# A change to a kernel

A Trainium2 kernel in raw Bass. Each change is traced through the code before it is run; then its result is given, and at the end why.

## The inputs

From the reference program:

~~~python
kernel_name = 'mk_rec_standalone_d1_rec_r8_ede5ce'
_drawn_inputs = setup_inputs
def setup_inputs(seed: int=0):
    np.random.seed(seed)
    _w = jnp.asarray
    def _rec_inputs():
        import jax
        import jax.numpy as jnp
        _rk = jax.random.key(seed)
        r_mask = jax.random.randint(jax.random.fold_in(_rk, 1), (512, 200), 0, 2, jnp.int32)
        return r_mask
    r_mask = _rec_inputs()
    def _L0_rec_setup():
        import jax, jax.numpy as jnp
        import numpy as np
        B, S, D = (512, 200, 64)
        POS_DIM = 2
        H1, H2 = (80, 40)
        NEG_INF = -1000000000.0
        key = jax.random.key(seed)
        ks = jax.random.split(key, 12)
        scale = lambda fan_in: 1.0 / np.sqrt(fan_in)
        return {'sequence_emb': jax.random.normal(ks[0], (B, S, D), dtype=jnp.float32), 'target_emb': jax.random.normal(ks[1], (B, D), dtype=jnp.float32), 'mask': jax.random.randint(ks[2], (B, S), 0, 2, dtype=jnp.int32), 'pos_emb': jax.random.normal(ks[3], (S, POS_DIM), dtype=jnp.float32) * 0.02, 'proj_w': jax.random.normal(ks[4], (D + POS_DIM, D), dtype=jnp.float32) * scale(D + POS_DIM), 'proj_b': jnp.zeros((D,), dtype=jnp.float32), 'w1': jax.random.normal(ks[5], (4 * D, H1), dtype=jnp.float32) * scale(4 * D), 'b1': jnp.zeros((H1,), dtype=jnp.float32), 'w2': jax.random.normal(ks[6], (H1, H2), dtype=jnp.float32) * scale(H1), 'b2': jnp.zeros((H2,), dtype=jnp.float32), 'w3': jax.random.normal(ks[7], (H2, 1), dtype=jnp.float32) * scale(H2), 'b3': jnp.zeros((1,), dtype=jnp.float32)}
    _L0_rec_all = _L0_rec_setup()
    _L0_rec_in = {k: v for k, v in _L0_rec_all.items() if k in ('sequence_emb', 'target_emb', 'pos_emb', 'proj_w', 'proj_b', 'w1', 'b1', 'w2', 'b2', 'w3', 'b3')}
    del _L0_rec_all
    return {'r_mask': r_mask, 'L0_rec_sequence_emb': _L0_rec_in['sequence_emb'], 'L0_rec_target_emb': _L0_rec_in['target_emb'], 'L0_rec_pos_emb': _L0_rec_in['pos_emb'], 'L0_rec_proj_w': _L0_rec_in['proj_w'], 'L0_rec_proj_b': _L0_rec_in['proj_b'], 'L0_rec_w1': _L0_rec_in['w1'], 'L0_rec_b1': _L0_rec_in['b1'], 'L0_rec_w2': _L0_rec_in['w2'], 'L0_rec_b2': _L0_rec_in['b2'], 'L0_rec_w3': _L0_rec_in['w3'], 'L0_rec_b3': _L0_rec_in['b3']}
def setup_inputs(seed=0):
    import zlib
    import numpy as np
    out = dict(_drawn_inputs(seed))
    spreads = {'L0_rec_proj_b': (0.0, 2.0), 'L0_rec_b1': (0.0, 2.0), 'L0_rec_b2': (0.0, 2.0)}
    factors = {'L0_rec_pos_emb': 64.0}
    for name, (base, spread) in spreads.items():
        noise = np.random.default_rng([zlib.crc32(name.encode()), seed]).standard_normal(out[name].shape)
        drawn = base * np.exp(spread * noise) if base else spread * noise
        out[name] = jnp.asarray(drawn.astype(out[name].dtype))
    for name, factor in factors.items():
        out[name] = (out[name] * factor).astype(out[name].dtype)
    return out
~~~

## The kernel

This version passes the check below. Parts that the changes do not touch are left out, as marked.

~~~python
import concourse.bass as bass
from concourse import mybir
from contextlib import ExitStack
def din_attention_program(nc, r_mask, seq, target, pos_emb, proj_w, proj_b, w1, b1, w2, b2, w3, b3, out):
    fp32 = mybir.dt.float32
    i32 = mybir.dt.int32
    ALU = mybir.AluOpType
    ACT = mybir.ActivationFunctionType
    AX = mybir.AxisListType
    B, S, D = seq.shape
    H1, H2 = w2.shape
    POS = pos_emb.shape[1]
    P = 128
    Q = B // P
    NP = S // 2
    NQ = S // 4
    NGRP = S // 8
    BLK = 16
    NBLK = -(-S // BLK)
    TILE = 32
    NT = P // TILE
    PPT = BLK // 2 // NT
    SQ = B // TILE
    HALF = 64
    HB = H1 - HALF
    SHARED = NBLK - 3
    KEPT = {SHARED: 2, SHARED + 1: 1, SHARED + 2: 1}
    MOST = Q - min(KEPT.values())
    NEG_INF = -1000000000.0
    LOWEST = -3.0e38
    NX, NZA, NZB, NG, NE, RING, SQRING = 8, 4, 2, 12, 3, 2, 4
    def steps_of(c):
        return min(BLK, S - c * BLK)
    def pairs_of(c):
        return steps_of(c) // 2
    def last_pair(c):
        return (c * BLK + steps_of(c)) // 2 - 1
    def block_of_last_group(g):
        c = g * 8 // BLK
        return c if 0 <= g < NGRP and 4 * g + 3 == last_pair(c) else None
    L2_LAG, L3_LAG, ST_LAG = 1, 2, 3
    seq_v = seq.rearrange("(q p) s d -> p q s d", p=P)
    seq_sq = seq.rearrange("(r k) (m i) (h d) -> i h r k m d", r=TILE, i=2, h=2)
# ... lines 44 to 47 left out
    with ctx:
        ctx.enter_context(nc.allow_non_contiguous_dma(reason="squares of 32 features, small vectors, the position table"))
        def sb(name, shape, dt=fp32):
            return ctx.enter_context(nc.sbuf_tensor(name, shape, dt))
        def ps(name, n=512):
            return ctx.enter_context(nc.psum_tensor(name, [P, n], fp32))
        def sem(name):
            return ctx.enter_context(nc.semaphore(name))
        seq_sb = [sb(f"seq_sb{r}", [P, Q, BLK, D]) for r in range(RING)]
        squares = [sb(f"squares{r}", [P, SQ, 4, TILE]) for r in range(SQRING)]
# ... lines 58 to 62 left out
        proj_b2 = sb("proj_b2", [P, 1])
# ... lines 64 to 67 left out
        w2_raw = sb("w2_raw", [H1, H2])
        w2_two = sb("w2_two", [P, H2])
        b2_2 = sb("b2_2", [P, 1])
        w3_2 = sb("w3_2", [P, 1])
        b3_sb = sb("b3_sb", [P, 1])
        ident = sb("ident", [P, P])
# ... lines 74 to 80 left out
        P_t = sb("P_t", [D, S])
        P_pair = sb("P_pair", [P, NP])
        UA = sb("UA", [P, 512])
        UB = sb("UB", [P, 512])
        b1_2 = sb("b1_2", [P, 2])
        VA = sb("VA", [P, S])
        VB = sb("VB", [P, NGRP])
        w2s = sb("w2s", [H1, 2, HALF])
        w2A = sb("w2A", [P, HALF])
        w2B = sb("w2B", [P, 2, HALF])
        repeat = sb("repeat", [H1, 8, HB])
        parity = sb("parity", [P, 2, 1])
        w3s = sb("w3s", [P, PPT, TILE])
# ... lines 94 to 99 left out
        G = [sb(f"G{r}", [P, 512]) for r in range(NG)]
# ... lines 101 to 103 left out
        E = [sb(f"E{r}", [P, Q, BLK + 1]) for r in range(NE)]
# ... lines 105 to 110 left out
        pB = ps("pB")
        pT = ps("pT")
        pL2 = [ps(f"pL2{i}") for i in range(4)]
        def bank3(c):
            return pB if c < NBLK - 1 else pL2[0]
        def bank_st(c):
            return pB if c < NBLK - 1 else pL2[1]
        sums = {NBLK - 2: pL2[2], NBLK - 1: pL2[3]}
        s_seq = [sem(f"seq_loaded{r}") for r in range(RING)]
        s_sq = [sem(f"squares_loaded{r}") for r in range(SQRING)]
        s_first = [sem(f"first_quads_loaded{u}") for u in range(4)]
# ... lines 122 to 125 left out
        s_pb = sem("projection_bias_loaded")
        s_small = sem("first_biases_loaded")
        s_w2 = sem("w2_loaded")
        s_late = sem("w3_and_biases_loaded")
        s_mask = sem("mask_loaded")
        s_zero = sem("columns_cleared")
        s_set = sem("gpsimd_setup")
        s_pset = sem("tensor_setup")
        s_vset = sem("vector_setup")
        s_aset = sem("scalar_setup")
# ... lines 136 to 140 left out
        s_zb = sem("targets_added_last_units")
# ... lines 142 to 144 left out
        s_g = sem("hidden2_done")
# ... lines 146 to 149 left out
        s_soft = sem("softmax_step")
# ... lines 151 to 159 left out
        s_fin = sem("final_step")
        s_out = sem("output_stored")
        SOFT, PART = 4, 5
        TGT_T, W_SET, P_SET, W2_SET, W3_SET, BIAS_SET = range(1, 7)
        TGT_TR, T_MM, P_MM, U_MM, V_MM, B1_MM, W2_MM, SUM_MM = range(1, 9)
        N_W1, N_SMALL, N_W2, N_LATE = 2, 2, 3, 5
        shared_bank = {SHARED: pT, SHARED + 1: pA[:, 0:512], SHARED + 2: pA[:, 512:1024]}
        def exp_v(c):
            w, k = steps_of(c) + 1, Q - KEPT[c]
            return shared_bank[c][:, 0:k * w].rearrange("p (q x) -> p q x", q=k)
        def part_v(c):
            k = Q - KEPT[c]
            return shared_bank[c][:, 256:256 + k * (D + 1)].rearrange("p (q d) -> p q d", q=k)
        def products_v(c):
            n, k = steps_of(c), Q - KEPT[c]
            return mix_v[c - NBLK + 2][:, 0:k * n * D].rearrange("p (q s d) -> p q s d", q=k, s=n)
        block = ctx.enter_context(nc.Block())
        def pairs_major(g):
            return squares[g][:, :, :, :].rearrange("p k m d -> p (k m d)").rearrange("p (m k d) -> p m k d", m=4, k=SQ)
        def load_first(queue, g, j, m):
            i, h = divmod(j, 2)
            queue.dma_start(pairs_major(g)[j * TILE:(j + 1) * TILE, m, :, :],
                            seq_sq[i, h, :, :, 4 * g + m, :]).then_inc(s_first[2 * g + m // 2], 16)
        def load_squares(queue, g, j):
            i, h = divmod(j, 2)
            queue.dma_start(squares[g % SQRING][j * TILE:(j + 1) * TILE, :, :, :],
                            seq_sq[i, h, :, :, 4 * g:4 * g + 4, :]).then_inc(s_sq[g % SQRING], 16)
        @block.sync
        def _(sp):
            sp.dma_start(tgt_sb[:, :, :], tgt_v).then_inc(s_tgt, 16)
            sp.dma_start(proj_t2[:, :, :], proj_w[0:D, :].unsqueeze(1).to_broadcast([D, 2, D])).then_inc(s_proj, 16)
            sp.dma_start(w1_sb[0:D, :, :], w1.rearrange("(n d) h -> d n h", d=D)).then_inc(s_w1, 16)
            for j in range(2):
                for m in range(2):
                    load_first(sp, 0, j, m)
            for g, m0 in ((0, 2), (1, 0), (1, 2)):
                for j in range(4):
                    for m in (m0, m0 + 1):
                        load_first(sp, g, j, m)
            for g in range(2, NGRP):
                if g >= SQRING:
                    sp.wait_ge(s_x1, 2 * (g - SQRING) + 2)
                for j in range(4):
                    load_squares(sp, g, j)
# ... lines 204 to 222 left out
        def _(act):
            act.dma_start(proj_p2[:, :, :], proj_w[D:D + POS, :].unsqueeze(1).to_broadcast([POS, 2, D]))\
               .then_inc(s_pos, 16)
            act.dma_start(pos_t[:, :], pos_emb.rearrange("s j -> j s")).then_inc(s_pos, 16)
            act.dma_start(w1_sb[D:2 * D, :, :], w1.rearrange("(n d) h -> d n h", d=D)).then_inc(s_w1, 16)
            act.wait_ge(s_set, 1)
            nc.scalar.activation(first_act[:, :], ones[:, :], ACT.Tanh)
            for j in range(2, 4):
                for m in range(2):
                    load_first(act, 0, j, m)
            act.wait_ge(s_pset, T_MM)
            nc.scalar.activation(T2[:, :], pT[:, :], ACT.Copy).then_inc(s_aset, 1)
            act.wait_ge(s_pset, U_MM)
            nc.scalar.activation(UA[:, :], pL2[0][:, :], ACT.Copy).then_inc(s_aset, 1)
            nc.scalar.activation(UB[:, :], pB[:, :], ACT.Copy).then_inc(s_aset, 1)
            act.wait_ge(s_pset, B1_MM)
            nc.scalar.activation(b1_2[:, :], pL2[2][:, 64:66], ACT.Copy, scale=0.5).then_inc(s_aset, 1)
            act.wait_ge(s_aset, 4)
            for h in range(2):
                half = slice(h * HALF, (h + 1) * HALF)
                nc.scalar.activation(VA[half, 0:S - 2 * h], pL2[1][half, 2 * h:S], ACT.Identity, scale=0.5,
                                     bias=b1_2[half, 0:1])
            nc.scalar.activation(VB[:, :], pL2[2][:, 0:NGRP], ACT.Identity, scale=0.5, bias=b1_2[:, 1:2])\
              .then_inc(s_aset, 1)
            def first_units(u):
                act.wait_ge(s_za, u + 1)
                if u == 0:
                    act.wait_ge(s_aset, 5)
                for i in range(2):
                    h = HidA[u % NZA][:, i, :]
                    last = nc.scalar.activation(h, h, ACT.Tanh, scale=0.5, bias=VA[:, 4 * u + i:4 * u + i + 1])
                last.then_inc(s_ha, 1)
            def second_layer(p):
                act.wait_ge(s_l2, p // 4 + 1)
                if p >= NG:
                    act.wait_ge(s_l3, (p - NG) * 2 // BLK + 1)
                if p == 0:
                    act.wait_ge(s_vset, BIAS_SET)
                nc.scalar.activation(G[p % NG][:, :], pL2[p % 4][:, :], ACT.Tanh, scale=0.5, bias=bias2[:, 0:1])\
                  .then_inc(s_g, 1)
            def copy_rows(c):
                act.wait_ge(s_l3, c + 1)
                if c >= 2:
                    act.wait_ge(s_st, c - 1)
                nc.scalar.activation(rows[c % 2][:, :].rearrange("p (r k) -> p r k", k=SQ),
                                     bank3(c)[:, :].rearrange("p (k r) -> p r k", r=TILE), ACT.Identity,
                                     bias=bias3[:, 0:1]).then_inc(s_rows, 1)
            def exponentials(c):
                act.wait_ge(s_soft, SOFT * c + 3)
                w = steps_of(c) + 1
                k = KEPT.get(c, Q)
                if k < Q:
                    if c > SHARED:
                        act.wait_ge(s_za, NQ)
                    nc.scalar.activation(exp_v(c), shifted[c % 2][:, k:Q, 0:w], ACT.Exp).then_inc(s_exp_v, 1)
                if c >= NE:
                    act.wait_ge(s_sum, c - NE + 1)
                nc.scalar.activation(E[c % NE][:, 0:k, 0:w], shifted[c % 2][:, 0:k, 0:w], ACT.Exp).then_inc(s_exp, 1)
            for n in range(NGRP + L2_LAG):
                g = n - L2_LAG
                if 0 <= g < NGRP:
                    act.wait_ge(s_zb, g + 1)
                    nc.scalar.activation(HidB[g % NZB][:, :], HidB[g % NZB][:, :], ACT.Tanh, scale=0.5,
                                         bias=VB[:, g:g + 1]).then_inc(s_hb, 1)
                if n < NGRP:
                    first_units(2 * n)
                c = block_of_last_group(n - L3_LAG)
                if c is not None and c < NBLK - 2:
                    copy_rows(c)
                c = block_of_last_group(n - ST_LAG)
                if c is not None and c < NBLK - 2:
                    exponentials(c)
                if 0 <= g < NGRP:
                    for j in range(4):
                        second_layer(4 * g + j)
# ... lines 298 to 304 left out
        def _(pe):
            def warm(count, bank=pA[:, 512:1024]):
                for _ in range(count):
                    nc.tensor.matmul(bank[:, 0:P], ident[:, :], ident[:, :], start=True, stop=True)
# ... lines 309 to 323 left out
            def setup_layer1_bias():
                pe.wait_ge(s_small, 16 * N_SMALL)
                nc.tensor.matmul(pL2[2][:, 64:65], b1_a[:, :, :].rearrange("k a m -> k (a m)"), ones[0:1, :],
                                 start=True, stop=True)
                nc.tensor.matmul(pL2[2][:, 65:66], b1_b[:, :, :].rearrange("k a m -> k (a m)"), ones[0:1, :],
                                 start=True, stop=True).then_inc(s_pset, 1)
            def wB_2d(n):
                return wB[:, n, :, :].rearrange("k a m -> k (a m)")
            def setup_biases():
                pe.wait_ge(s_vset, P_SET)
                nc.tensor.matmul(pL2[1][:, 0:S], w_tgt2[0:D, :], P_t[:, :], start=True, stop=True)
                for j in range(4):
                    last = nc.tensor.matmul(pL2[2][32 * j:32 * j + 32, 0:NGRP], wB_2d(2), P_pair[:, j:NP:4],
                                            start=True, stop=True)
                last.then_inc(s_pset, 1)
            def setup_targets():
                pe.wait_ge(s_vset, W_SET)
                pe.wait_ge(s_aset, 1)
                nc.tensor.matmul(pL2[0][:, :], w_tgt2[0:D, :], T2[0:D, :], start=True, stop=True)
                nc.tensor.matmul(pB[:, :], w_tgt2[D:2 * D, :], T2[D:2 * D, :], start=True, stop=True)\
                  .then_inc(s_pset, 1)
            def setup_layer2():
                pe.wait_ge(s_aset, 5)
                pe.wait_ge(s_set, 3)
                pe.wait_ge(s_w2, 16 * N_W2)
                nc.tensor.matmul(pL2[2][:, 0:H2], repeat[HALF:H1, :, :].rearrange("k a m -> k (a m)"),
                                 w2_raw[HALF:H1, :], start=True, stop=True).then_inc(s_pset, 1)
                pe.wait_ge(s_vset, W3_SET)
                nc.tensor.matmul(pL2[1][:, 0:1], w2s[:, :, :].rearrange("k a m -> k (a m)"), ones[0:H1, :],
                                 start=True, stop=True)
                nc.tensor.matmul(pL2[1][:, 8:9], w3s[0:H2, 0, 0:1].to_broadcast([H2, P]), ones[0:H2, :],
                                 start=True, stop=True).then_inc(s_pset, 1)
            def x1(p):
                return X1[p // 4 % 2][:, p % 4, :]
            def x2(p):
                return X2[p % NX][:, :]
            def layer1_first(u):
                pe.wait_ge(s_x2, 2 * u + 2)
                if u >= 1:
                    pe.wait_ge(s_za, u)
                for w, x in ((w_seq[:, 0:HALF], x1), (w1_sb[:, 3, 0:HALF], x2)):
                    for k in range(2):
                        for i in range(2):
                            half = slice(i * D, (i + 1) * D)
                            last = nc.tensor.matmul(pA[k * HALF:(k + 1) * HALF, i * 512:(i + 1) * 512], w[half, :],
                                                    x(2 * u + k)[half, :], start=(x is x1), stop=(x is x2))
                last.then_inc(s_l1a, 1)
            def layer1_last(g):
                if g >= 1:
                    pe.wait_ge(s_zb, g)
                for n, x in ((0, x1), (1, x2)):
                    for j in range(4):
                        last = nc.tensor.matmul(pB[32 * j:32 * j + 32, :], wB_2d(n), x(4 * g + j),
                                                start=(n == 0), stop=(n == 1))
                last.then_inc(s_l1b, 1)
            def layer2_first(g):
                if g >= 1:
                    pe.wait_ge(s_g, 4 * g)
                else:
                    pe.wait_ge(s_vset, BIAS_SET)
                for k in range(2):
                    u = 2 * g + k
                    pe.wait_ge(s_ha, u + 1)
                    for i in range(2):
                        for r in range(2):
                            half = slice(r * HALF, (r + 1) * HALF)
                            nc.tensor.matmul(pL2[2 * k + r][i * HALF:(i + 1) * HALF, :], w2A[half, :],
                                             HidA[u % NZA][half, i, :], start=True, stop=False)
            def layer2_last(g):
                pe.wait_ge(s_hb, g + 1)
                for j in range(4):
                    quarter = slice(32 * j, 32 * j + 32)
                    last = nc.tensor.matmul(pL2[j][:, :], w2B[quarter, :, :].rearrange("k a m -> k (a m)"),
                                            HidB[g % NZB][quarter, :], start=False, stop=True)
                last.then_inc(s_l2, 1)
            def layer3(c, groups):
                pe.wait_ge(s_zb, groups)
                if 0 < c < NBLK - 1:
                    pe.wait_ge(s_soft, SOFT * c)
                pe.wait_ge(s_g, last_pair(c) + 1)
                per = pairs_of(c) // NT
                for k in range(per):
                    for j in range(NT):
                        p = c * BLK // 2 + j * per + k
                        last = nc.tensor.matmul(bank3(c)[j * TILE:(j + 1) * TILE, :], w3s[:, k, :], G[p % NG][:, :],
                                                start=(k == 0), stop=(k == per - 1))
                last.then_inc(s_l3, 1)
            def transpose_scores(c, groups):
                pe.wait_ge(s_zb, groups)
                if c > 0:
                    pe.wait_ge(s_soft, SOFT * c)
                pe.wait_ge(s_rows, c + 1)
                for q in range(Q):
                    last = nc.tensor.transpose(bank_st(c)[:, q * P:(q + 1) * P], rows[c % 2][:, q * P:(q + 1) * P],
                                               ident[:, :])
                last.then_inc(s_st, 1)
            setup_targets()
            setup_biases()
            setup_layer1_bias()
            warm(8)
            def add_products(c, part):
                n, k = steps_of(c) // 2, Q - KEPT[c]
                pe.wait_ge(s_prod, 2 * (c - SHARED - 1) + part + 1)
                for x in range(n):
                    last = nc.tensor.matmul(sums[c][:, 0:k * D].rearrange("p (q d) -> p q d", q=k), ident[:, :],
                                            products_v(c)[:, :, part * n + x, :], start=(part == 0 and x == 0),
                                            stop=(part == 1 and x == n - 1))
                if part == 1:
                    last.then_inc(s_added, 1)
            for n in range(NGRP + L2_LAG):
                if n < NGRP:
                    layer1_first(2 * n)
                if n == 0:
                    setup_layer2()
                    warm(5, pL2[3])
                    pe.wait_ge(s_aset, 3)
                c = block_of_last_group(n - ST_LAG)
                if c is not None:
                    transpose_scores(c, n)
                c = block_of_last_group(n - L3_LAG)
                if c is not None and n < NGRP:
                    layer3(c, n)
                g = n - L2_LAG
                if 0 <= g < NGRP:
                    layer2_first(g)
                if n < NGRP:
                    layer1_first(2 * n + 1)
                if 0 <= g < NGRP:
                    layer2_last(g)
                if n < NGRP:
                    c = block_of_last_group(n - L3_LAG)
                    if c is not None:
                        pe.wait_ge(s_rows, c + 1)
                    c = block_of_last_group(n - ST_LAG)
                    if c is not None:
                        pe.wait_ge(s_soft, SOFT * (c + 1))
                    layer1_last(n)
            layer3(NBLK - 2, NGRP)
            layer3(NBLK - 1, NGRP)
            transpose_scores(NBLK - 2, NGRP)
            transpose_scores(NBLK - 1, NGRP)
            for c in (NBLK - 2, NBLK - 1):
                for part in range(2):
                    add_products(c, part)
        @block.gpsimd
        def _(pool):
# ... lines 470 to 483 left out
            for h in range(2):
                pool.dma_start(b2_2[h * HALF:h * HALF + H2, :], b2.rearrange("(h a) -> h a", a=1)).then_inc(s_late, 16)
                pool.dma_start(w3_2[h * HALF:h * HALF + H2, :], w3).then_inc(s_late, 16)
            pool.dma_start(b3_sb[:, :], b3.rearrange("(a b) -> a b", a=1).to_broadcast([P, 1])).then_inc(s_late, 16)
            pool.wait_ge(s_set, 2)
            nc.gpsimd.tensor_copy(repeat[HALF:H1, :, :], ident[HALF:H1, HALF:H1].unsqueeze(1).to_broadcast([HB, 8, HB]))\
              .then_inc(s_set, 1)
            pool.wait_ge(s_set, 3)
            for r in range(2):
                nc.gpsimd.memset(masked[r][:, :, 1:BLK + 1], NEG_INF).then_inc(s_fill, 1)
            nc.gpsimd.memset(acc[:, :, :], 0.0).then_inc(s_tree, 1)
            steps = 1
            for c in range(NBLK):
# ... lines 497 to 524 left out
        def _(dve):
            nc.vector.memset(b2_2[:, :], 0.0)
            nc.vector.memset(w3_2[:, :], 0.0).then_inc(s_zero, 1)
            nc.vector.memset(wB[:, :, :, :], 0.0).then_inc(s_zero, 1)
            nc.vector.memset(w2s[:, :, :], 0.0)
            nc.vector.memset(w2A[:, :], 0.0)
            nc.vector.memset(w2B[:, :, :], 0.0)
            nc.vector.memset(w3s[:, :, :], 0.0)
            nc.vector.memset(masked[0][:, :, 0:1], LOWEST)
            def transpose_quad(u):
                g, k = divmod(u, 2)
                if g < 2:
                    dve.wait_ge(s_first[u], 16 * 8)
                    source = pairs_major(g)[:, 2 * k:2 * k + 2, :, :]
                else:
                    dve.wait_ge(s_sq[g % SQRING], 64 * ((g - 2) // SQRING + 1))
                    dve.wait_ge(s_l1b, g - 1)
                    source = squares[g % SQRING][:, :, 2 * k:2 * k + 2, :].rearrange("p k m d -> p m k d")
                nc.vector.transpose(X1[g % 2][:, 2 * k:2 * k + 2, :], source).then_inc(s_x1, 1)
            def products(u):
                dve.wait_ge(s_x1, u + 1)
                for p in (2 * u, 2 * u + 1):
                    if p >= NX:
                        dve.wait_ge(s_l1b, (p - NX) // 4 + 1)
                    nc.vector.scalar_tensor_tensor(out=X2[p % NX][:, :], in0=pT[:, :], scalar=P_pair[:, p:p + 1],
                                                   in1=X1[p // 4 % 2][:, p % 4, :], op0=ALU.add, op1=ALU.mult)\
                      .then_inc(s_x2, 1)
            dve.wait_ge(s_pset, TGT_TR)
            nc.vector.tensor_copy(tgt_t[:, :].rearrange("d (k r) -> d k r", r=TILE),
                                  pA[0:D, 0:512].rearrange("d (r k) -> d k r", k=SQ)).then_inc(s_vset, 1)
            dve.wait_ge(s_w1, 16 * N_W1)
            for h, n, h0, h1 in ((0, 2, 0, HALF), (1, 8, HALF, H1)):
                half = slice(h * D, (h + 1) * D)
                nc.vector.tensor_tensor(w_tgt2[half, :].rearrange("p (n h) -> p n h", n=n),
# ... lines 559 to 562 left out
            for h in range(2):
# ... lines 564 to 567 left out
                last = nc.vector.tensor_tensor(wB[half, 2, h, :], w1_sb[half, 0, HALF:H1], w1_sb[half, 2, HALF:H1],
                                               ALU.add)
            last.then_inc(s_vset, 1)
            dve.wait_ge(s_pset, P_MM)
            dve.wait_ge(s_pb, 16 * 2)
            nc.vector.tensor_scalar(P_t[:, :], pL2[3][0:D, 0:S], proj_b2[0:D, 0:1], None, ALU.add)
            for h in range(2):
                half = slice(h * D, (h + 1) * D)
                last = nc.vector.tensor_scalar(P_pair[half, :], pL2[3][half, h:S:2], proj_b2[half, 0:1], None, ALU.add)
            last.then_inc(s_vset, 1)
            def layer2_inputs():
                dve.wait_ge(s_w2, 16 * N_W2)
                nc.vector.tensor_scalar(w2A[:, 0:H2], w2_two[:, :], 0.5, None, ALU.mult)
                for i in range(2):
                    last = nc.vector.tensor_scalar(w2s[:, i, 0:H2], w2_raw[:, :], 0.5, None, ALU.mult)
                last.then_inc(s_vset, 1)
                dve.wait_ge(s_late, 16 * N_LATE)
                flat = w3s[:, :, :].rearrange("p k c -> p (k c)")
                for i in range(2):
                    half = slice(i * HALF, i * HALF + H2)
                    last = nc.vector.tensor_scalar(flat[half, i::TILE + 2],
                                                   w3_2[half, :].to_broadcast([H2, PPT]), 0.5, None, ALU.mult)
                last.then_inc(s_vset, 1)
            transpose_quad(0)
            dve.wait_ge(s_vset, P_SET)
            dve.wait_ge(s_aset, 1)
            products(0)
            layer2_inputs()
            transpose_quad(1)
            products(1)
            def layer2_weights():
                dve.wait_ge(s_set, 2)
                nc.vector.tensor_reduce(parity[:, :, :], ident[:, :].rearrange("p (j i h) -> p i j h", j=4, i=2), AX.XY,
                                        ALU.add).then_inc(s_zero, 1)
                dve.wait_ge(s_zero, 3)
                dve.wait_ge(s_pset, W2_MM)
                for i in range(2):
                    nc.vector.tensor_scalar(w2B[:, i, 0:H2], pL2[2][:, 0:H2], parity[:, i, :], 0.5, ALU.mult, ALU.mult)
                dve.wait_ge(s_pset, SUM_MM)
                nc.vector.tensor_scalar(bias2[:, :], pL2[1][:, 0:1], b2_2[:, 0:1], 0.5, ALU.add, ALU.mult)
                nc.vector.tensor_tensor(bias3[:, :], pL2[1][:, 8:9], b3_sb[:, :], ALU.add).then_inc(s_vset, 1)
# ... lines 609 to 626 left out
            def last_products(c):
                n, q0 = steps_of(c), KEPT[c]
                k = Q - q0
                dve.wait_ge(s_exp_v, c - SHARED + 1)
                dve.wait_ge(s_seq[c % RING], 16 * (c // RING + 1))
                if c == SHARED + 1:
                    dve.wait_ge(s_part, PART)
                for part in range(2):
                    x = slice(part * n // 2, (part + 1) * n // 2)
                    nc.vector.tensor_tensor(products_v(c)[:, :, x, :], seq_sb[c % RING][:, q0:Q, x, :],
                                            exp_v(c)[:, :, 1 + x.start:1 + x.stop].unsqueeze(3)
                                            .to_broadcast([P, k, n // 2, D]), ALU.mult).then_inc(s_prod, 1)
# ... lines 639 to 658 left out
            def softmax_step(c):
                n = steps_of(c)
                x = n // NT
                scores = bank_st(c)[:, :].rearrange("p (q j x) -> p q j x", q=Q, j=NT)[:, :, :, 0:x]
                new_max = bank_st(c)[:, :].rearrange("p (q x) -> p q x", q=Q)[:, :, TILE - 1:TILE]
                dve.wait_ge(s_st, c + 1)
                dve.wait_ge(s_fill, c + 1)
                if c == 0:
                    dve.wait_ge(s_mask, 16)
                nc.vector.copy_predicated(
                    masked[c % 2][:, :, 1:n + 1].rearrange("p q (j x) -> p q j x", j=NT),
                    mask_i[:, :, c * BLK:c * BLK + n].rearrange("p q (j x) -> p q j x", j=NT),
                    scores).then_inc(s_soft, 1)
                dve.wait_ge(s_soft, SOFT * c + 1)
                nc.vector.tensor_reduce(new_max, masked[c % 2][:, :, 0:n + 1], AX.X, ALU.max).then_inc(s_soft, 1)
                dve.wait_ge(s_soft, SOFT * c + 2)
                if c >= 2:
                    dve.wait_ge(s_exp, c - 1)
                nc.vector.tensor_tensor(shifted[c % 2][:, :, 0:n + 1], masked[c % 2][:, :, 0:n + 1],
                                        new_max.to_broadcast([P, Q, n + 1]), ALU.subtract).then_inc(s_soft, 1)
                nc.vector.tensor_copy(masked[(c + 1) % 2][:, :, 0:1], new_max).then_inc(s_soft, 1)
            def targets_first(u):
                dve.wait_ge(s_l1a, u + 1)
                if u >= NZA:
                    dve.wait_ge(s_l2, (u - NZA) // 2 + 1)
                nc.vector.tensor_tensor(HidA[u % NZA][:, :, :], pA[:, :].rearrange("p (i b) -> p i b", i=2),
                                        UA[:, :].unsqueeze(1).to_broadcast([P, 2, 512]), ALU.add).then_inc(s_za, 1)
            def targets_last(g):
                dve.wait_ge(s_l1b, g + 1)
                if g >= NZB:
                    dve.wait_ge(s_l2, g - NZB + 1)
                nc.vector.tensor_tensor(HidB[g % NZB][:, :], pB[:, :], UB[:, :], ALU.add).then_inc(s_zb, 1)
            dve.wait_ge(s_aset, 3)
            targets_first(0)
            for n in range(NGRP):
                if 0 <= n - 1 < NGRP:
                    targets_last(n - 1)
                if n + 1 < NGRP:
                    transpose_quad(2 * n + 2)
                if 0 < n < NGRP:
                    targets_first(2 * n)
                c = block_of_last_group(n - ST_LAG)
                if c is not None:
                    softmax_step(c)
                if n + 1 < NGRP:
                    products(2 * n + 2)
                    transpose_quad(2 * n + 3)
                if n < NGRP:
                    targets_first(2 * n + 1)
                if n == 0:
                    layer2_weights()
# ... lines 710 to 725 left out
_INS = ['r_mask', 'L0_rec_sequence_emb', 'L0_rec_target_emb', 'L0_rec_pos_emb', 'L0_rec_proj_w', 'L0_rec_proj_b',
        'L0_rec_w1', 'L0_rec_b1', 'L0_rec_w2', 'L0_rec_b2', 'L0_rec_w3', 'L0_rec_b3']
def kernel(**inputs):
# ... lines 729 to 734 left out
    for name in _INS:
        a = _np.ascontiguousarray(inputs[name])
        arrays[f"in_{name}"] = a
        args.append(nc.dram_tensor(f"in_{name}", a.shape, _mybir.dt.from_np(a.dtype), kind="ExternalInput").ap())
    b, _, d = inputs['L0_rec_sequence_emb'].shape
    out = nc.dram_tensor("out_dram", (b, d), _mybir.dt.float32, kind="ExternalOutput").ap()
# ... lines 741 to 744 left out
~~~

## The check

Each version is built for the chip and then run in the instruction-level simulator with its race detector on. The run must end, and the outputs must be finite and agree with the reference within bounds. A version can fail by a data race, a semaphore race, a deadlock, NaN or inf, wrong values, a read of memory that it has not written, or a refusal by the build. The simulator fills memory that was never written with NaN and refuses most reads of bytes that still belong to an earlier tile.

## Change 1, to the kernel above

~~~diff
--- before.py
+++ after.py
@@ -114,7 +114,7 @@
         def bank3(c):
             return pB if c < NBLK - 1 else pL2[0]
         def bank_st(c):
-            return pB if c < NBLK - 1 else pL2[1]
+            return pL2[0] if c < NBLK - 2 else pB if c == NBLK - 2 else pL2[1]
         sums = {NBLK - 2: pL2[2], NBLK - 1: pL2[3]}
         s_seq = [sem(f"seq_loaded{r}") for r in range(RING)]
         s_sq = [sem(f"squares_loaded{r}") for r in range(SQRING)]
@@ -160,7 +160,9 @@
         s_fin = sem("final_step")
         s_out = sem("output_stored")
         SOFT, PART = 4, 5
-        TGT_T, W_SET, P_SET, W2_SET, W3_SET, BIAS_SET = range(1, 7)
+        TGT_T, W_SET, BIAS_SET = range(1, 4)
+        T_SET, P_SET, UA_SET, UB_SET, B1_SET, V_SET = range(1, 7)
+        IDENT_SET, CLEAR_SET, REPEAT_SET, W2_SET, W3_SET = 2, 3, 4, 7, 9
         TGT_TR, T_MM, P_MM, U_MM, V_MM, B1_MM, W2_MM, SUM_MM = range(1, 9)
         N_W1, N_SMALL, N_W2, N_LATE = 2, 2, 3, 5
         shared_bank = {SHARED: pT, SHARED + 1: pA[:, 0:512], SHARED + 2: pA[:, 512:1024]}
@@ -174,12 +176,14 @@
             n, k = steps_of(c), Q - KEPT[c]
             return mix_v[c - NBLK + 2][:, 0:k * n * D].rearrange("p (q s d) -> p q s d", q=k, s=n)
         block = ctx.enter_context(nc.Block())
-        def pairs_major(g):
-            return squares[g][:, :, :, :].rearrange("p k m d -> p (k m d)").rearrange("p (m k d) -> p m k d", m=4, k=SQ)
-        def load_first(queue, g, j, m):
+        def quads_major(g):
+            return squares[g][:, :, :, :].rearrange("p k m d -> p (k m d)")\
+                .rearrange("p (a k m d) -> p a k m d", a=2, k=SQ, m=2)
+        def load_first(queue, u, j):
             i, h = divmod(j, 2)
-            queue.dma_start(pairs_major(g)[j * TILE:(j + 1) * TILE, m, :, :],
-                            seq_sq[i, h, :, :, 4 * g + m, :]).then_inc(s_first[2 * g + m // 2], 16)
+            g, a = divmod(u, 2)
+            queue.dma_start(quads_major(g)[j * TILE:(j + 1) * TILE, a, :, :, :],
+                            seq_sq[i, h, :, :, 2 * u:2 * u + 2, :]).then_inc(s_first[u], 16)
         def load_squares(queue, g, j):
             i, h = divmod(j, 2)
             queue.dma_start(squares[g % SQRING][j * TILE:(j + 1) * TILE, :, :, :],
@@ -189,13 +193,9 @@
             sp.dma_start(tgt_sb[:, :, :], tgt_v).then_inc(s_tgt, 16)
             sp.dma_start(proj_t2[:, :, :], proj_w[0:D, :].unsqueeze(1).to_broadcast([D, 2, D])).then_inc(s_proj, 16)
             sp.dma_start(w1_sb[0:D, :, :], w1.rearrange("(n d) h -> d n h", d=D)).then_inc(s_w1, 16)
-            for j in range(2):
-                for m in range(2):
-                    load_first(sp, 0, j, m)
-            for g, m0 in ((0, 2), (1, 0), (1, 2)):
-                for j in range(4):
-                    for m in (m0, m0 + 1):
-                        load_first(sp, g, j, m)
+            for u, squares_of_it in ((0, 2), (1, 3), (2, 4)):
+                for j in range(squares_of_it):
+                    load_first(sp, u, j)
             for g in range(2, NGRP):
                 if g >= SQRING:
                     sp.wait_ge(s_x1, 2 * (g - SQRING) + 2)
@@ -228,16 +228,22 @@
             act.wait_ge(s_set, 1)
             nc.scalar.activation(first_act[:, :], ones[:, :], ACT.Tanh)
             for j in range(2, 4):
-                for m in range(2):
-                    load_first(act, 0, j, m)
+                load_first(act, 0, j)
+            load_first(act, 1, 3)
             act.wait_ge(s_pset, T_MM)
             nc.scalar.activation(T2[:, :], pT[:, :], ACT.Copy).then_inc(s_aset, 1)
+            act.wait_ge(s_pset, P_MM)
+            act.wait_ge(s_pb, 16 * 2)
+            for h in range(2):
+                half = slice(h * D, (h + 1) * D)
+                nc.scalar.activation(P_pair[half, :], pL2[3][half, h:S:2], ACT.Identity, bias=proj_b2[half, 0:1])
+            nc.scalar.activation(P_t[:, :], pL2[3][0:D, 0:S], ACT.Identity, bias=proj_b2[0:D, 0:1]).then_inc(s_aset, 1)
             act.wait_ge(s_pset, U_MM)
             nc.scalar.activation(UA[:, :], pL2[0][:, :], ACT.Copy).then_inc(s_aset, 1)
             nc.scalar.activation(UB[:, :], pB[:, :], ACT.Copy).then_inc(s_aset, 1)
             act.wait_ge(s_pset, B1_MM)
             nc.scalar.activation(b1_2[:, :], pL2[2][:, 64:66], ACT.Copy, scale=0.5).then_inc(s_aset, 1)
-            act.wait_ge(s_aset, 4)
+            act.wait_ge(s_aset, B1_SET)
             for h in range(2):
                 half = slice(h * HALF, (h + 1) * HALF)
                 nc.scalar.activation(VA[half, 0:S - 2 * h], pL2[1][half, 2 * h:S], ACT.Identity, scale=0.5,
@@ -247,7 +253,7 @@
             def first_units(u):
                 act.wait_ge(s_za, u + 1)
                 if u == 0:
-                    act.wait_ge(s_aset, 5)
+                    act.wait_ge(s_aset, V_SET)
                 for i in range(2):
                     h = HidA[u % NZA][:, i, :]
                     last = nc.scalar.activation(h, h, ACT.Tanh, scale=0.5, bias=VA[:, 4 * u + i:4 * u + i + 1])
@@ -284,14 +290,14 @@
                     act.wait_ge(s_zb, g + 1)
                     nc.scalar.activation(HidB[g % NZB][:, :], HidB[g % NZB][:, :], ACT.Tanh, scale=0.5,
                                          bias=VB[:, g:g + 1]).then_inc(s_hb, 1)
+                c = block_of_last_group(n - ST_LAG)
+                if c is not None and c < NBLK - 2:
+                    exponentials(c)
                 if n < NGRP:
                     first_units(2 * n)
                 c = block_of_last_group(n - L3_LAG)
                 if c is not None and c < NBLK - 2:
                     copy_rows(c)
-                c = block_of_last_group(n - ST_LAG)
-                if c is not None and c < NBLK - 2:
-                    exponentials(c)
                 if 0 <= g < NGRP:
                     for j in range(4):
                         second_layer(4 * g + j)
@@ -330,7 +336,7 @@
             def wB_2d(n):
                 return wB[:, n, :, :].rearrange("k a m -> k (a m)")
             def setup_biases():
-                pe.wait_ge(s_vset, P_SET)
+                pe.wait_ge(s_aset, P_SET)
                 nc.tensor.matmul(pL2[1][:, 0:S], w_tgt2[0:D, :], P_t[:, :], start=True, stop=True)
                 for j in range(4):
                     last = nc.tensor.matmul(pL2[2][32 * j:32 * j + 32, 0:NGRP], wB_2d(2), P_pair[:, j:NP:4],
@@ -338,17 +344,17 @@
                 last.then_inc(s_pset, 1)
             def setup_targets():
                 pe.wait_ge(s_vset, W_SET)
-                pe.wait_ge(s_aset, 1)
+                pe.wait_ge(s_aset, T_SET)
                 nc.tensor.matmul(pL2[0][:, :], w_tgt2[0:D, :], T2[0:D, :], start=True, stop=True)
                 nc.tensor.matmul(pB[:, :], w_tgt2[D:2 * D, :], T2[D:2 * D, :], start=True, stop=True)\
                   .then_inc(s_pset, 1)
             def setup_layer2():
-                pe.wait_ge(s_aset, 5)
-                pe.wait_ge(s_set, 3)
+                pe.wait_ge(s_aset, V_SET)
+                pe.wait_ge(s_set, REPEAT_SET)
                 pe.wait_ge(s_w2, 16 * N_W2)
                 nc.tensor.matmul(pL2[2][:, 0:H2], repeat[HALF:H1, :, :].rearrange("k a m -> k (a m)"),
                                  w2_raw[HALF:H1, :], start=True, stop=True).then_inc(s_pset, 1)
-                pe.wait_ge(s_vset, W3_SET)
+                pe.wait_ge(s_set, W3_SET)
                 nc.tensor.matmul(pL2[1][:, 0:1], w2s[:, :, :].rearrange("k a m -> k (a m)"), ones[0:H1, :],
                                  start=True, stop=True)
                 nc.tensor.matmul(pL2[1][:, 8:9], w3s[0:H2, 0, 0:1].to_broadcast([H2, P]), ones[0:H2, :],
@@ -398,8 +404,6 @@
                 last.then_inc(s_l2, 1)
             def layer3(c, groups):
                 pe.wait_ge(s_zb, groups)
-                if 0 < c < NBLK - 1:
-                    pe.wait_ge(s_soft, SOFT * c)
                 pe.wait_ge(s_g, last_pair(c) + 1)
                 per = pairs_of(c) // NT
                 for k in range(per):
@@ -408,10 +412,7 @@
                         last = nc.tensor.matmul(bank3(c)[j * TILE:(j + 1) * TILE, :], w3s[:, k, :], G[p % NG][:, :],
                                                 start=(k == 0), stop=(k == per - 1))
                 last.then_inc(s_l3, 1)
-            def transpose_scores(c, groups):
-                pe.wait_ge(s_zb, groups)
-                if c > 0:
-                    pe.wait_ge(s_soft, SOFT * c)
+            def transpose_scores(c):
                 pe.wait_ge(s_rows, c + 1)
                 for q in range(Q):
                     last = nc.tensor.transpose(bank_st(c)[:, q * P:(q + 1) * P], rows[c % 2][:, q * P:(q + 1) * P],
@@ -420,7 +421,7 @@
             setup_targets()
             setup_biases()
             setup_layer1_bias()
-            warm(8)
+            warm(6)
             def add_products(c, part):
                 n, k = steps_of(c) // 2, Q - KEPT[c]
                 pe.wait_ge(s_prod, 2 * (c - SHARED - 1) + part + 1)
@@ -435,33 +436,32 @@
                     layer1_first(2 * n)
                 if n == 0:
                     setup_layer2()
-                    warm(5, pL2[3])
-                    pe.wait_ge(s_aset, 3)
+                    warm(4, pL2[3])
+                    pe.wait_ge(s_aset, UB_SET)
+                g = n - L2_LAG
                 c = block_of_last_group(n - ST_LAG)
                 if c is not None:
-                    transpose_scores(c, n)
-                c = block_of_last_group(n - L3_LAG)
-                if c is not None and n < NGRP:
-                    layer3(c, n)
-                g = n - L2_LAG
+                    pe.wait_ge(s_soft, SOFT * (c + 1))
                 if 0 <= g < NGRP:
                     layer2_first(g)
                 if n < NGRP:
                     layer1_first(2 * n + 1)
+                c = block_of_last_group(n - L3_LAG)
+                if c is not None and n < NGRP:
+                    layer3(c, n)
                 if 0 <= g < NGRP:
                     layer2_last(g)
                 if n < NGRP:
-                    c = block_of_last_group(n - L3_LAG)
                     if c is not None:
                         pe.wait_ge(s_rows, c + 1)
-                    c = block_of_last_group(n - ST_LAG)
+                    layer1_last(n)
                     if c is not None:
-                        pe.wait_ge(s_soft, SOFT * (c + 1))
-                    layer1_last(n)
+                        pe.wait_ge(s_g, 4 * g + 1)
+                        transpose_scores(c)
             layer3(NBLK - 2, NGRP)
             layer3(NBLK - 1, NGRP)
-            transpose_scores(NBLK - 2, NGRP)
-            transpose_scores(NBLK - 1, NGRP)
+            transpose_scores(NBLK - 2)
+            transpose_scores(NBLK - 1)
             for c in (NBLK - 2, NBLK - 1):
                 for part in range(2):
                     add_products(c, part)
@@ -485,10 +485,28 @@
                 pool.dma_start(b2_2[h * HALF:h * HALF + H2, :], b2.rearrange("(h a) -> h a", a=1)).then_inc(s_late, 16)
                 pool.dma_start(w3_2[h * HALF:h * HALF + H2, :], w3).then_inc(s_late, 16)
             pool.dma_start(b3_sb[:, :], b3.rearrange("(a b) -> a b", a=1).to_broadcast([P, 1])).then_inc(s_late, 16)
-            pool.wait_ge(s_set, 2)
+            nc.gpsimd.memset(w2s[:, :, :], 0.0)
+            nc.gpsimd.memset(w2A[:, :], 0.0)
+            nc.gpsimd.memset(w3s[:, :, :], 0.0).then_inc(s_set, 1)
+            pool.wait_ge(s_set, CLEAR_SET)
             nc.gpsimd.tensor_copy(repeat[HALF:H1, :, :], ident[HALF:H1, HALF:H1].unsqueeze(1).to_broadcast([HB, 8, HB]))\
               .then_inc(s_set, 1)
-            pool.wait_ge(s_set, 3)
+            pool.wait_ge(s_set, REPEAT_SET)
+            pool.wait_ge(s_w2, 16 * N_W2)
+            nc.gpsimd.tensor_scalar(w2A[:, 0:H2], w2_two[:, :], 0.5, None, ALU.mult).then_inc(s_set, 1)
+            for i in range(2):
+                pool.wait_ge(s_set, REPEAT_SET + 1 + i)
+                nc.gpsimd.tensor_scalar(w2s[:, i, 0:H2], w2_raw[:, :], 0.5, None, ALU.mult).then_inc(s_set, 1)
+            pool.wait_ge(s_late, 16 * N_LATE)
+            flat = w3s[:, :, :].rearrange("p k c -> p (k c)")
+            for i in range(2):
+                half = slice(i * HALF, i * HALF + H2)
+                pool.wait_ge(s_set, W2_SET + i)
+                nc.gpsimd.tensor_scalar(flat[half, i::TILE + 2], w3_2[half, :].to_broadcast([H2, PPT]), 0.5, None,
+                                        ALU.mult).then_inc(s_set, 1)
+            pool.wait_ge(s_set, W3_SET)
+            for j in range(4):
+                load_first(pool, 3, j)
             for r in range(2):
                 nc.gpsimd.memset(masked[r][:, :, 1:BLK + 1], NEG_INF).then_inc(s_fill, 1)
             nc.gpsimd.memset(acc[:, :, :], 0.0).then_inc(s_tree, 1)
@@ -526,16 +544,13 @@
             nc.vector.memset(b2_2[:, :], 0.0)
             nc.vector.memset(w3_2[:, :], 0.0).then_inc(s_zero, 1)
             nc.vector.memset(wB[:, :, :, :], 0.0).then_inc(s_zero, 1)
-            nc.vector.memset(w2s[:, :, :], 0.0)
-            nc.vector.memset(w2A[:, :], 0.0)
             nc.vector.memset(w2B[:, :, :], 0.0)
-            nc.vector.memset(w3s[:, :, :], 0.0)
             nc.vector.memset(masked[0][:, :, 0:1], LOWEST)
             def transpose_quad(u):
                 g, k = divmod(u, 2)
                 if g < 2:
-                    dve.wait_ge(s_first[u], 16 * 8)
-                    source = pairs_major(g)[:, 2 * k:2 * k + 2, :, :]
+                    dve.wait_ge(s_first[u], 16 * 4)
+                    source = quads_major(g)[:, k, :, :, :].rearrange("p k m d -> p m k d")
                 else:
                     dve.wait_ge(s_sq[g % SQRING], 64 * ((g - 2) // SQRING + 1))
                     dve.wait_ge(s_l1b, g - 1)
@@ -552,6 +567,9 @@
             dve.wait_ge(s_pset, TGT_TR)
             nc.vector.tensor_copy(tgt_t[:, :].rearrange("d (k r) -> d k r", r=TILE),
                                   pA[0:D, 0:512].rearrange("d (r k) -> d k r", k=SQ)).then_inc(s_vset, 1)
+            dve.wait_ge(s_set, 2)
+            nc.vector.tensor_reduce(parity[:, :, :], ident[:, :].rearrange("p (j i h) -> p i j h", j=4, i=2), AX.XY,
+                                    ALU.add).then_inc(s_zero, 1)
             dve.wait_ge(s_w1, 16 * N_W1)
             for h, n, h0, h1 in ((0, 2, 0, HALF), (1, 8, HALF, H1)):
                 half = slice(h * D, (h + 1) * D)
@@ -568,37 +586,12 @@
                 last = nc.vector.tensor_tensor(wB[half, 2, h, :], w1_sb[half, 0, HALF:H1], w1_sb[half, 2, HALF:H1],
                                                ALU.add)
             last.then_inc(s_vset, 1)
-            dve.wait_ge(s_pset, P_MM)
-            dve.wait_ge(s_pb, 16 * 2)
-            nc.vector.tensor_scalar(P_t[:, :], pL2[3][0:D, 0:S], proj_b2[0:D, 0:1], None, ALU.add)
-            for h in range(2):
-                half = slice(h * D, (h + 1) * D)
-                last = nc.vector.tensor_scalar(P_pair[half, :], pL2[3][half, h:S:2], proj_b2[half, 0:1], None, ALU.add)
-            last.then_inc(s_vset, 1)
-            def layer2_inputs():
-                dve.wait_ge(s_w2, 16 * N_W2)
-                nc.vector.tensor_scalar(w2A[:, 0:H2], w2_two[:, :], 0.5, None, ALU.mult)
-                for i in range(2):
-                    last = nc.vector.tensor_scalar(w2s[:, i, 0:H2], w2_raw[:, :], 0.5, None, ALU.mult)
-                last.then_inc(s_vset, 1)
-                dve.wait_ge(s_late, 16 * N_LATE)
-                flat = w3s[:, :, :].rearrange("p k c -> p (k c)")
-                for i in range(2):
-                    half = slice(i * HALF, i * HALF + H2)
-                    last = nc.vector.tensor_scalar(flat[half, i::TILE + 2],
-                                                   w3_2[half, :].to_broadcast([H2, PPT]), 0.5, None, ALU.mult)
-                last.then_inc(s_vset, 1)
             transpose_quad(0)
-            dve.wait_ge(s_vset, P_SET)
-            dve.wait_ge(s_aset, 1)
+            dve.wait_ge(s_aset, P_SET)
             products(0)
-            layer2_inputs()
             transpose_quad(1)
             products(1)
             def layer2_weights():
-                dve.wait_ge(s_set, 2)
-                nc.vector.tensor_reduce(parity[:, :, :], ident[:, :].rearrange("p (j i h) -> p i j h", j=4, i=2), AX.XY,
-                                        ALU.add).then_inc(s_zero, 1)
                 dve.wait_ge(s_zero, 3)
                 dve.wait_ge(s_pset, W2_MM)
                 for i in range(2):
@@ -688,22 +681,25 @@
                 if g >= NZB:
                     dve.wait_ge(s_l2, g - NZB + 1)
                 nc.vector.tensor_tensor(HidB[g % NZB][:, :], pB[:, :], UB[:, :], ALU.add).then_inc(s_zb, 1)
-            dve.wait_ge(s_aset, 3)
+            dve.wait_ge(s_aset, UB_SET)
             targets_first(0)
             for n in range(NGRP):
                 if 0 <= n - 1 < NGRP:
                     targets_last(n - 1)
+                c = block_of_last_group(n - ST_LAG)
+                if c is not None:
+                    softmax_step(c)
                 if n + 1 < NGRP:
                     transpose_quad(2 * n + 2)
                 if 0 < n < NGRP:
                     targets_first(2 * n)
-                c = block_of_last_group(n - ST_LAG)
-                if c is not None:
-                    softmax_step(c)
                 if n + 1 < NGRP:
                     products(2 * n + 2)
+                if n == 0:
+                    targets_first(1)
+                if n + 1 < NGRP:
                     transpose_quad(2 * n + 3)
-                if n < NGRP:
+                if 0 < n < NGRP:
                     targets_first(2 * n + 1)
                 if n == 0:
                     layer2_weights()
~~~

### Trace

1. Hunks in order.
   - `bank_st` moves score transposes of blocks 0..10 from `pB` to `pL2[0]`.
   - The `s_vset`, `s_aset`, `s_set` constants are renumbered.
   - `load_first` takes a quad `u` and two steps per DMA (`s_first`, `squares[0..1]`), from sync, scalar and gpsimd.
   - Scalar now writes `P_pair` and `P_t`, and `exponentials` moves ahead of `first_units`.
   - Tensor changes its waits, moves `layer3` behind `layer1_first(2n+1)` and `transpose_scores` behind `layer1_last`, and shortens the warm-ups.
   - Gpsimd takes the clears and scaling of `w2s`, `w2A`, `w3s`.
   - Vector loses those and the position writes, reduces `parity` early, and runs `softmax_step` earlier.

2. Sizes: S=200, NGRP=25, NBLK=13, SHARED=10. `block_of_last_group(g)` gives c at g=2c+1 for c=0..11, and c=12 at g=24. `layer3(c)` therefore runs at n=2c+3 for c=0..10 (n=3..23). `softmax_step(c)` runs at n=2c+4 (n=4..24).

3. Do the first loads add up? For u=0, sync issues j=0,1 and scalar j=2,3. For u=1, sync issues j=0..2 and scalar j=3. For u=2 sync issues four, and for u=3 gpsimd issues four. Each totals 64, matching `dve.wait_ge(s_first[u], 16 * 4)`. A destination slice is [32,16,2,32] and the source `seq_sq[i, h, :, :, 2 * u:2 * u + 2, :]` is [32,16,2,32]. The flat 2048 splits as 2·16·2·32. The transpose reads `p m k d`, [128,2,16,32], in the order the later groups use. `squares[1]` is reloaded for g=5 only after `s_x1` reaches 4, so all first quads have been read.

4. `s_aset`: T2 gives 1, `P_t` 2, UA 3, UB 4, b1_2 5, VB 6, matching the constants. Scalar waits `P_MM` and `s_pb` before reading `pL2[3]` and `proj_b2`. `P_pair` is issued before `P_t` on a strict-FIFO engine, so `s_aset` 2 covers both. Readers are `products(0)` after `dve.wait_ge(s_aset, P_SET)` and `setup_biases` after the same value. Vector's first read of `pT` also lies behind 2, hence behind scalar's T2 read of that bank. No cycle appears: P_MM precedes U_MM on the tensor engine by the constant order.

5. `s_vset`: `tgt_t` 1, `wB` 2, `bias3` 3, once the three removed increments are gone. BIAS_SET=3 agrees.

6. `s_set`: 1 and 2 come from gpsimd setup, whose lines are left out; the old wait for 2 before `repeat` reads `ident` fixes that numbering. The clears give 3, `repeat` 4, `w2A` 5, `w2s` 6 and 7, `w3s` 8 and 9. The in-engine waits are 3, 4, 5, 6, 7, 8, each the preceding increment, so every scaling write follows its clear. The Trainium skill warns that gpsimd cores are not ordered across instructions; these waits supply the order. `flat[half, i::34]` of 64 columns has two elements, equal to PPT=2. Operands are in SBUF and fp32.

7. Does vector read `b2_2` and `b3_sb` unordered now that its `s_late` wait is gone? It still has `dve.wait_ge(s_pset, SUM_MM)`. That matmul follows `pe.wait_ge(s_set, W3_SET)`, and increment 9 follows `pool.wait_ge(s_late, 16 * N_LATE)`. The chain covers all five DMAs. `layer2_first` and `layer3` read `w2A` and `w3s` on the tensor engine behind the same `s_set` 9.

8. Setup liveness: `setup_layer2` needs `s_set` 9 and `s_aset` 6, neither of which depends on the vector loop. Vector then runs `targets_first(0)`, quad 2, products 2, `targets_first(1)`. The last needs `layer1_first(1)`, which needs `s_za` 1 and `s_x2` 4, both already issued. `transpose_quad(3)` needs only gpsimd's DMAs. `layer2_weights` waits `s_zero` 3, met by the early `parity` reduction after `s_set` 2.

9. The riskiest piece is `pL2[0]`. At n=3, g=2: `layer2_last(2)` writes it, and `second_layer(8)` reads it and raises `s_g` to 9. The tensor engine then runs `pe.wait_ge(s_g, 4 * g + 1)`, that is 9, and `transpose_scores(0)`. Scalar meanwhile reads only `pL2[1..3]`. At n=4, `pe.wait_ge(s_soft, 4)` precedes `layer2_first(3)`, so the last softmax read of the bank is finished. The accumulation groups opened by `layer2_first` close in `layer2_last` before the transposes. Middle trip n=13, c=5: `s_g` 49, then `s_soft` 24 at n=14. Last trip n=23, c=10: `s_g` 89, then `s_soft` 44 at n=24.

10. `pB` without the softmax waits: `layer3(c)` waits `s_zb` ≥ n, so `targets_last(n-1)` has read it. `layer1_last(n)` waits `s_rows` c+1; `c` still holds the L3 value there. For the tail, `layer3(11)` waits `s_zb` 25, and block 10's row copy was awaited at n=23. `transpose_scores(11)` reuses `pB` after `s_rows` 12. `layer3(12)` writes `pL2[0]` after `s_g` 100. Block 10's softmax was awaited at n=24. `transpose_scores(12)` writes `pL2[1]` after `s_rows` 13; the same `s_g` 100 freed it.

11. Can the new order deadlock at n=3? Tensor: `layer1_first(6)`, `layer2_first(2)`, `layer1_first(7)` (`s_za` 7 from vector at n=3), `layer3(0)` (`s_zb` 3, `s_g` 8, the latter from scalar at n=2). Scalar: HidB, `first_units(6)`, `copy_rows(0)` on `s_l3` 1, then `second_layer(8)` on `s_l2` 3. `layer2_last(2)` needs only `s_hb` 3. At n=4 vector does `targets_last(3)`, then softmax on `s_st` 1, issued at the end of tensor's n=3. Scalar's `exponentials(0)` waits `s_soft` 3, from that same softmax. Tensor's wait for `s_soft` 4 follows `layer1_first(8)`, whose inputs came earlier. No cycle.

12. Rings: `second_layer(12)` at n=4 waits `s_l3` 1, given at n=3; p=20 at n=6 waits 2, given at n=5; p=99 waits 11, given at n=23. `copy_rows(c)` waits `s_st` c-1 before reusing `rows`. `exponentials(10)` writes `pT` at n=24 after `s_soft` 43. `products` is issued only while n+1<NGRP, so the last readers of `pT` precede that softmax on vector's queue. `E` keeps its `s_sum` wait; last_sums and share_sum are partly left out.

13. Weighing: each removed wait has a replacement or a transitive chain, and every count matches. The riskiest access is `transpose_scores` into `pL2[0]`, closed by `pe.wait_ge(s_g, 4 * g + 1)` before it and `pe.wait_ge(s_soft, SOFT * (c + 1))` after it. The remaining doubt lies in unprinted setup lines and the gpsimd operands. The forecast is a pass.

Verdict before the run: it passes the check (chance of passing: 84 in 100).

### Result

The version passed the check. It also gave the right result on a Trainium2 chip.

## Why change 1 passed

A near version failed with a data race:

~~~text
RaceCondition: Serialization hazard (Pool instruction with Q7 core 4 writing SBUF partitions 64-79 then Pool instruction with Q7 core 0 writing SBUF partitions 64-79): the earlier instruction is Pool instruction #23 and engine Pool is only synchronized with Pool instructions through #8 when the current instruction issues; two Q7 cores both reading, or both writing, the same 16 SBUF partitions at the same time can corrupt data and hang the Pool engine (seen on trn2 hardware). Make the Pool engine wait for the earlier instruction's completion before it issues the current one.
Earlier instruction:
[cut]
~~~

From that version to this one:

~~~diff
--- before.py
+++ after.py
@@ -163,5 +163,5 @@
         TGT_T, W_SET, BIAS_SET = range(1, 4)
         T_SET, P_SET, UA_SET, UB_SET, B1_SET, V_SET = range(1, 7)
-        IDENT_SET, CLEAR_SET, REPEAT_SET, W2_SET, W3_SET = range(2, 7)
+        IDENT_SET, CLEAR_SET, REPEAT_SET, W2_SET, W3_SET = 2, 3, 4, 7, 9
         TGT_TR, T_MM, P_MM, U_MM, V_MM, B1_MM, W2_MM, SUM_MM = range(1, 9)
         N_W1, N_SMALL, N_W2, N_LATE = 2, 2, 3, 5
@@ -489,20 +489,21 @@
             nc.gpsimd.memset(w2A[:, :], 0.0)
             nc.gpsimd.memset(w3s[:, :, :], 0.0).then_inc(s_set, 1)
-            pool.wait_ge(s_set, IDENT_SET)
+            pool.wait_ge(s_set, CLEAR_SET)
             nc.gpsimd.tensor_copy(repeat[HALF:H1, :, :], ident[HALF:H1, HALF:H1].unsqueeze(1).to_broadcast([HB, 8, HB]))\
               .then_inc(s_set, 1)
             pool.wait_ge(s_set, REPEAT_SET)
             pool.wait_ge(s_w2, 16 * N_W2)
-            nc.gpsimd.tensor_scalar(w2A[:, 0:H2], w2_two[:, :], 0.5, None, ALU.mult)
+            nc.gpsimd.tensor_scalar(w2A[:, 0:H2], w2_two[:, :], 0.5, None, ALU.mult).then_inc(s_set, 1)
             for i in range(2):
-                last = nc.gpsimd.tensor_scalar(w2s[:, i, 0:H2], w2_raw[:, :], 0.5, None, ALU.mult)
-            last.then_inc(s_set, 1)
+                pool.wait_ge(s_set, REPEAT_SET + 1 + i)
+                nc.gpsimd.tensor_scalar(w2s[:, i, 0:H2], w2_raw[:, :], 0.5, None, ALU.mult).then_inc(s_set, 1)
             pool.wait_ge(s_late, 16 * N_LATE)
             flat = w3s[:, :, :].rearrange("p k c -> p (k c)")
             for i in range(2):
                 half = slice(i * HALF, i * HALF + H2)
-                last = nc.gpsimd.tensor_scalar(flat[half, i::TILE + 2], w3_2[half, :].to_broadcast([H2, PPT]), 0.5, None,
-                                               ALU.mult)
-            last.then_inc(s_set, 1)
+                pool.wait_ge(s_set, W2_SET + i)
+                nc.gpsimd.tensor_scalar(flat[half, i::TILE + 2], w3_2[half, :].to_broadcast([H2, PPT]), 0.5, None,
+                                        ALU.mult).then_inc(s_set, 1)
+            pool.wait_ge(s_set, W3_SET)
             for j in range(4):
                 load_first(pool, 3, j)
~~~

The place most easily broken is the setup work moved to gpsimd. Its instructions start at different partitions: `repeat[HALF:H1, :, :]` starts at 64, `w2A[:, 0:H2]` at 0, `w2s` at 0, and the `w3s` halves at 0 and 64. Q7 cores are counted from an operand's start partition, so different cores serve partitions 64-79 in successive instructions: core 4 for a start of 0, core 0 for a start of 64.

The rule comes from the message: two cores must not both write (or both read) the same 16 partitions at once, and the Pool engine must wait for the earlier instruction's completion. The Trainium skill's GPSIMD page agrees that consecutive Pool instructions are no barrier between cores.

Here `pool.wait_ge(s_set, CLEAR_SET)` (3) stands between the clears from partition 0 and the `repeat` copy; the copy and each scaling then increment `s_set`, and the next instruction waits for it (4 to 8); `pool.wait_ge(s_set, W3_SET)` (9) holds the later memsets behind the last scaling.

The near version waited only `IDENT_SET` (2) before `repeat`, which the clears do not raise, and did not separate the scalings. Its message, core 4 writing 64-79 and then core 0, likely names the `w3s` clear followed by the `repeat` copy; the first to second `w3s` scaling does not fit, since 40 partitions from 0 never reach 64.

The trace in hindsight. The forecast was right, and step 6 decided it: it lists waits 3, 4, 5, 6, 7, 8, each on the preceding increment, and cites the skill's warning about core order. It gives the reason as "every scaling write follows its clear"; the same waits also keep two cores off one partition group, which it does not spell out. Step 11's "`layer1_first(7)` (`s_za` 7 from vector at n=3)" recounts correctly: `targets_first(6)` runs at n=3. Steps 3 to 5 and 7 to 12 recount correctly too. The one slip is in step 6: its list of in-engine waits leaves out the last, `pool.wait_ge(s_set, W3_SET)` on 9, which the repair also added.

Step 6 rests on left-out setup lines for `s_set` 1 and 2, and step 12 leaves `last_sums` and `share_sum` open. The pass settles those, and the doubt over gpsimd operands, for this version; the correct chip result supports it.

To carry over. When setup work moves to gpsimd, list each instruction's start partition and require a wait on the earlier instruction's completion wherever different Q7 cores touch the same 16 partitions, even if the buffers differ.
